# Gated linear attention with routed memories, then expert-choice feed-forward layer

A Trainium2 kernel in raw Bass, and a series of changes to it. Each change is traced through the code, then its result is given.

The kernel normalises 4,096 tokens and runs gated linear attention over 24 groups of 512 rows: 8 shared groups and 16 groups of routed rows loaded from `x_c`. TensorE puts gate, key, query and value products in PSUM banks 4 to 7 and scores, chunk updates and outputs in banks 0 to 3; ScalarE copies results to SBUF, and VectorE forms decays, masked scores and chunk states. The TensorE loop is skewed by one group: iteration `g` begins group `g` and finishes group `g - 1`. Afterwards eight experts each take 512 rows, which GpSimd gathers by indirect DMA into three `xe` slots and later scatters with an add into the output. Each engine follows its own instruction stream, and counting semaphores order the streams.

## The inputs

The reference program's inputs, by name, type and shape:

~~~text
L0_attn_x: float32 [8, 512, 256]
L0_attn_w_gate: float32 [256, 4]
L0_attn_w_q: float32 [256, 128]
L0_attn_w_k: float32 [4, 256, 128]
L0_attn_w_v: float32 [4, 256, 256]
L0_attn_w_gk1: float32 [4, 256, 16]
L0_attn_w_gk2: float32 [4, 16, 128]
L0_attn_b_gk: float32 [4, 128]
L0_attn_w_ks: float32 [256, 128]
L0_attn_w_vs: float32 [256, 256]
L0_attn_w_gk1s: float32 [256, 16]
L0_attn_w_gk2s: float32 [16, 128]
L0_attn_b_gks: float32 [128]
L0_attn_w_g: float32 [256, 256]
L0_attn_w_o: float32 [256, 256]
L0_attn_norm_w: float32 [64]
L0_ffn_Ws: float32 [256, 8]
L0_ffn_bs: float32 [8]
L0_ffn_W1: float32 [8, 256, 1024]
L0_ffn_b1: float32 [8, 1024]
L0_ffn_W2: float32 [8, 1024, 256]
L0_ffn_b2: float32 [8, 256]
~~~

## The kernel

This version passes the check below. Parts that the changes do not touch are left out, as marked.

~~~python
from contextlib import ExitStack
import concourse.bass as bass
from concourse import mybir
F32 = mybir.dt.float32
BF16 = mybir.dt.bfloat16
I32 = mybir.dt.int32
ALU = mybir.AluOpType
ACT = mybir.ActivationFunctionType
AX = mybir.AxisListType
P = 128
B, S, D = 8, 512, 256
NT = B * S // P
TB = S // P
NH, HDK, HDV = 4, 32, 64
M, CAP = 4, 256
LOW = 16
NS = M + 1
SHARED = M
CH = 64
NCH = S // CH
NSH = B
NG = NSH + B * M * CAP // S
MROWS = M * CAP
GATED = 1360.0
E, F = 8, 1024
POOL_DIGITS = 12
NW = 4
KTOP = B * S // E
JT = KTOP // P
FT = F // P
GN = 16.0
EPS = 1e-5
ARENA = 16 * 1024
OUT_OF_RANGE = float(1 << 20)
def pieces(g):
    if g < NSH:
        return ((SHARED, 0, S),)
    m = 2 * ((g - NSH) % 2)
    return ((m, 0, CAP), (m + 1, CAP, S))
def routed(b):
    if b < B - 1:
        return range(max(b - 3, 0), b - 2)
    return range(b - 3 if b == B - 1 else b - 2, min(b - 1, B))
def build(nc, x, w_gate, w_q, w_k, w_v, w_gk1, w_gk2, b_gk, w_ks, w_vs, w_gk1s, w_gk2s, b_gks, w_g, w_o,
          norm_w, Ws, bs, W1, b1, W2, b2, out):
    xf = x.rearrange("b s d -> (b s) d")
    outf = out.rearrange("b s d -> (b s) d")
    x_c = [nc.dram_tensor(f"x_c{b}", (MROWS, D), F32, kind="Internal").ap() for b in range(B)]
    o_s = nc.dram_tensor("o_s", (B * S, D), F32, kind="Internal").ap()
    o_m = [nc.dram_tensor(f"o_m{b}", (MROWS, D), F32, kind="Internal").ap() for b in range(B)]
    x_p = nc.dram_tensor("x_p", (B * S, D + E), F32, kind="Internal").ap()
    with ExitStack() as ctx:
        def sb(name, shape, dt=F32):
            return ctx.enter_context(nc.sbuf_tensor(name, shape, dt))
        def sem(name):
            return ctx.enter_context(nc.semaphore(name))
        def sems(name, n):
            return [sem(f"{name}{i}") for i in range(n)]
        attn = ctx.enter_context(nc.psum_tensor("attn", [P, 4, 512], F32))
        flat = [ctx.enter_context(nc.psum_tensor(f"bank{i}", [P, 512], F32)) for i in range(4, 8)]
# ... lines 61 to 105 left out
        arena_at = [0]
        def carve(shape, dt=F32, of=None):
            n = 1
            for d in shape[1:]:
# ... lines 110 to 195 left out
        idxc = sb("idxc", [P, 2, 16], I32)
        idxs = sb("idxs", [P, E, JT], I32)
        xT_flat = xT[:, :, :, :].rearrange("p b k s -> p (b k s)")
        gs_flat = gs[:, :, :].rearrange("p t d -> p (t d)")
        w_room = [at[:, 4096 * h:4096 * h + 4096] for at in (xT_flat, gs_flat) for h in range(2)]
        w1s = [r[:, 0:2 * F].rearrange("p (k f) -> p k f", k=2) for r in w_room]
        w2s = [r[:, 2 * F:2 * F + FT * D].rearrange("p (f d) -> p f d", f=FT) for r in w_room]
        ht = big[:, :].rearrange("p (r f t) -> p r f t", r=2, f=FT)
        arena_at[0] = 0
        xe = dv("xe", [P, 3, JT, D + E])
        xet = dv("xet", [P, 2, 2, KTOP])
        yb = dv("yb", [P, JT, D])
        ye = dv("ye", [P, 2, JT, D])
        c_step = sem("c_step")
        c_dve = sem("c_dve")
        wg_in = sem("wg_in")
        w_in = sem("w_in")
        wl_in = sem("wl_in"); w_tp = sem("w_tp"); w_t = sem("w_t"); w_mm = sem("w_mm"); w_z = sem("w_z")
        w_in2 = sem("w_in2")
        zero_st = sem("zero_st")
        x_in = sems("x_in", 4)
        a_st = sem("a_st"); a_mv = sem("a_mv"); a_lnv = sem("a_lnv"); a_rstd = sem("a_rstd")
        a_xn = sem("a_xn")
        a_tp = sem("a_tp"); a_xt = sem("a_xt"); a_g = sem("a_g"); a_eg = sem("a_eg")
        a_lg = sem("a_lg"); a_1 = sem("a_1"); a_2 = sem("a_2"); a_3 = sem("a_3"); a_gs = sem("a_gs")
        r_step = sem("r_step"); r_sub = sem("r_sub"); r_exp = sem("r_exp"); r_rout = sem("r_rout")
# ... lines 222 to 240 left out
        s_step = sem("s_step"); s_sub = sem("s_sub"); s_exp = sem("s_exp"); s_p8 = sem("s_p8"); p8_st = sem("p8_st")
        s_tp = sem("s_tp")
        s_bit = sem("s_bit"); s_cand2 = sem("s_cand2"); s_cmp = sem("s_cmp"); s_cnt = sem("s_cnt")
        s_four = sem("s_four"); s_add = sem("s_add"); s_cand = sem("s_cand"); s_base = sem("s_base")
        s_incl = sem("s_incl"); s_offs = sem("s_offs"); s_place = sem("s_place"); s_back = sem("s_back")
        s_digit = sem("s_digit"); s_oh = sem("s_oh"); s_idx = sem("s_idx"); s_idxc = sem("s_idxc")
        idx_in = sems("idx_in", E)
        b1_t = sem("b1_t"); b1_c = sem("b1_c")
        e_w = sems("e_w", NW); e_x = sems("e_x", 3)
        e_tp = sem("e_tp")
        e_xt = sem("e_xt")
        e_h = sem("e_h"); e_gl = sem("e_gl")
        e_y = sem("e_y"); e_yb = sem("e_yb"); e_ye = sem("e_ye")
        e_st = sem("e_st")
        block = ctx.enter_context(nc.Block())
        @block.gpsimd
        def _(pool):
            done = [0]
            def step(ins):
                done[0] += 1
                ins.then_inc(c_step, 1)
                pool.wait_ge(c_step, done[0])
            def select(ap, pattern, base, mult, op=ALU.is_ge, fill=0.0):
                step(nc.gpsimd.affine_select(out=ap, in_=ap, compare_op=op, fill=fill, base=base,
                                             pattern=pattern, channel_multiplier=mult))
# ... lines 266 to 294 left out
            assert done[0] == CONST_STEPS, done[0]
            pool.wait_ge(c_dve, 2)
            nc.gpsimd.tensor_copy(below[:, :], same[:, :]).then_inc(c_step, 1)
            pool.wait_ge(c_step, CONST_STEPS + 1)
            nc.gpsimd.affine_select(out=below[:, :], in_=below[:, :], compare_op=ALU.is_ge, fill=0.0, base=-1,
                                    pattern=[[1, P]], channel_multiplier=-1).then_inc(c_step, 1)
            pool.wait_ge(r_idx, 4)
            pool.wait_ge(zero_st, 16 * B)
            for b in range(B):
                for j in range(TB):
# ... lines 305 to 309 left out
            for q in range(B // 2):
                pool.wait_ge(scat[q], 16 * 4 * TB)
            for b in range(B):
                pool.wait_ge(d_st[0], 16 * (NSH // 2 + 1 + b))
                pool.wait_ge(d_st[1], 16 * (NSH // 2 + 1 + b))
                if b >= 4:
                    pool.wait_ge(f_oa, b - 3)
                for j in range(TB):
                    for k in range(2):
                        t = b * TB + j
                        nc.gpsimd.indirect_dma_start(
                            og[:, b % 4, k, j, :], None, o_m[b],
                            bass.IndirectOffsetOnAxis(gidx[:, k, t:t + 1], 0),
                            bounds_check=MROWS - 1, oob_is_err=False).then_inc(f_g[b % 4], 16)
            et = lambda a: a.rearrange("p (e t) -> p e t", e=E)
            pool.wait_ge(s_digit, 1)
            for c in range(POOL_DIGITS):
                ins = nc.gpsimd.tensor_scalar(oha[:, :, c, :], et(digit_bf[:, 0, :]), float(c), None, ALU.is_equal)
            ins.then_inc(s_oh, 1)
            pool.wait_ge(p8_st, 32)
            for r in range(2):
                pool.wait_ge(xp_st[r], 16 * B // 2)
                pool.wait_ge(out_st[r], 16 * B // 2)
            def gather(e):
                pool.wait_ge(idx_in[e], 16)
                if e >= 3:
                    pool.wait_ge(e_tp, 2 * (e - 2))
                    pool.wait_ge(e_ye, JT * (e - 2))
                for j in range(JT):
                    nc.gpsimd.indirect_dma_start(
                        xe[:, e % 3, j, :], None, x_p, bass.IndirectOffsetOnAxis(idxs[:, e, j:j + 1], 0),
                        bounds_check=B * S - 1, oob_is_err=False).then_inc(e_x[e % 3], 16)
            gather(0)
            gather(1)
            gather(2)
            for e in range(E):
                if e:
                    pool.wait_ge(e_st, 16 * JT * e)
                for j in range(JT):
                    pool.wait_ge(e_ye, JT * e + j + 1)
                    nc.gpsimd.indirect_dma_start(
                        outf, bass.IndirectOffsetOnAxis(idxs[:, e, j:j + 1], 0), ye[:, e % 2, j, :], None,
                        bounds_check=B * S - 1, oob_is_err=True, compute_op=ALU.add).then_inc(e_st, 16)
                if e + 3 < E:
                    gather(e + 3)
            pool.wait_ge(e_st, 16 * JT * E)
        @block.sync
        def _(sp):
            def load_x(b):
                if b >= 4:
                    sp.wait_ge(a_xn, TB * (b - 3))
                sp.dma_start(xa[:, b % 4, :, :],
                             xf[S * b:S * b + S, :].rearrange("(t p) d -> p t d", p=P)).then_inc(x_in[b % 4], 16)
            for b in range(4):
                load_x(b)
            kp = lambda w: w.rearrange("(k p) n -> p k n", p=P)
            sp.dma_start(wq[:, :, :], kp(w_q)).then_inc(w_in, 16)
            for m in range(NS):
                sp.dma_start(wk[:, m, :, :], kp(w_ks if m == SHARED else w_k[m])).then_inc(w_in, 16)
                sp.dma_start(wv[:, m, :, :], kp(w_vs if m == SHARED else w_v[m])).then_inc(w_in, 16)
            for b in range(4, B):
                load_x(b)
# ... lines 372 to 380 left out
            def load_group(g):
                n = g - NSH
                sp.wait_ge(scat[n // 4], 16 * 4 * TB)
                if n >= 2:
                    sp.wait_ge(d_xp, 2 * (n - 2) + 2)
                else:
                    sp.wait_ge(d_v, 2 * 2)
                rows = x_c[n // 2][S * (n % 2):S * (n % 2) + S, :]
                sp.dma_start(xin[:, n % 2, :, :], rows.rearrange("(t p) d -> p t d", p=P)).then_inc(d_in[n % 2], 16)
            def store_group(g):
                sp.wait_ge(d_ob, g + 1)
                n = g - NSH
                rows = o_s[S * g:S * g + S, :] if g < NSH else o_m[n // 2][S * (n % 2):S * (n % 2) + S, :]
                sp.dma_start(rows.rearrange("(t p) d -> p t d", p=P), ob[:, g % 2, :, :]).then_inc(d_st[g % 2], 16)
            for g in range(NG + 2):
                if g >= 2:
# ... lines 397 to 399 left out
            def load_osh(b):
                if b >= 3:
                    sp.wait_ge(f_oa, b - 2)
                sp.dma_start(osh[b % 3], o_s[S * b:S * b + S, :].rearrange("(t p) d -> p t d", p=P))\
                    .then_inc(f_sh[b % 3], 16)
            def load_xr(b):
                if b >= 2:
                    sp.wait_ge(f_x1, 2 * (b - 1))
                sp.dma_start(xr[:, b % 2, :, :], xf[S * b:S * b + S, :].rearrange("(t p) d -> p t d", p=P))\
                    .then_inc(x_re[b % 2], 16)
            for r in range(2):
                sp.wait_ge(d_st[r], 16 * (NG // 2))
            load_osh(0)
            load_osh(1)
# ... lines 414 to 429 left out
            def load_w(e):
                if e == 2:
                    sp.wait_ge(e_tp, 2)
                if e >= NW:
                    sp.wait_ge(e_y, JT * (e - NW + 1))
                sp.dma_start(w1s[e % NW], W1[e].rearrange("(k p) f -> p k f", p=P)).then_inc(e_w[e % NW], 16)
                sp.dma_start(w2s[e % NW], W2[e].rearrange("(f p) d -> p f d", p=P)).then_inc(e_w[e % NW], 16)
# ... lines 437 to 443 left out
            for e in range(E):
                sp.dma_start(idxs[:, e, :], idxc[32 * (e % 4):32 * (e % 4) + 32, e // 4, :]
                             .rearrange("p (l j) -> p l j", j=JT)).then_inc(idx_in[e], 16)
            for e in range(2, E):
                load_w(e)
        @block.scalar
        def _(act):
# ... lines 451 to 467 left out
            for i, n in ((0, 4), (1, 4), (2, 2)):
                nc.scalar.activation(tiles[0:LOW, 4 * i:4 * i + n, :],
                                     bank[4 + i][0:LOW, 0:P * n].rearrange("p (m n) -> p m n", m=n),
                                     ACT.Copy).then_inc(w_t, 1)
            nc.scalar.activation(bcol[:, :], bank[7][:, 0:NS], ACT.Copy).then_inc(w_t, 1)
            act.wait_ge(w_mm, 1)
            tiles = wz[:, :, :, :].rearrange("p m k n -> p (m k) n")
            for i, n in ((0, 4), (1, 4), (2, 2)):
                nc.scalar.activation(tiles[:, 4 * i:4 * i + n, :],
                                     bank[4 + i][:, 0:P * n].rearrange("p (m n) -> p m n", m=n),
                                     ACT.Copy).then_inc(w_z, 1)
            def a_copy(t, j):
                act.wait_ge(a_tp, t + 1)
                nc.scalar.activation(xT[:, t // TB, :, P * (t % TB):P * (t % TB) + P],
                                     bank[j % 2][:, 0:D].rearrange("p (k t) -> p k t", k=2),
                                     ACT.Copy).then_inc(a_xt, 1)
            def a_slot(b_std, b_tile):
                if b_std is not None:
# ... lines 486 to 505 left out
            for b in range(1, B):
                a_slot(b, b - 1)
            a_slot(None, B - 1)
            act.wait_ge(r_sub, 1)
            nc.scalar.activation(rt[1][:, :, :], rt[0][:, :, :], ACT.Exp).then_inc(r_exp, 1)
            def rows_in(g, k):
                n = g - NSH
                act.wait_ge(d_xp, 2 * n + k + 1)
                act.wait_ge(d_v, 2 * (g - 2) + 2)
                nc.scalar.activation(xt[:, n % 2, k, :], bank[4], ACT.Copy).then_inc(d_xt, 1)
            def values(g, h):
                act.wait_ge(d_v, 2 * g + h + 1)
                if g >= 2:
                    act.wait_ge(d_o, g - 1)
                nc.scalar.activation(vv[:, g % 2, 2 * h:2 * h + 2, :],
                                     bank[7].rearrange("p (j d) -> p j d", j=2), ACT.Copy).then_inc(d_vs, 1)
            for g in range(NG + 2):
                if g >= 2:
                    n = g - 2
                    act.wait_ge(d_o, n + 1)
                    if n >= 2:
                        act.wait_ge(d_st[n % 2], 16 * (n // 2))
                    nc.scalar.activation(ob[:, n % 2, :, :].rearrange("p j (h v) -> p h j v", h=NH),
                                         attn[:, :, 0:TB * HDV].rearrange("p h (j v) -> p h j v", j=TB),
                                         ACT.Copy).then_inc(d_ob, 1)
                if 1 <= g <= NG:
                    n = g - 1
                    act.wait_ge(d_kp, n + 1)
                    if n >= 1:
                        act.wait_ge(d_u, n)
                    nc.scalar.activation(kt[:, :, :].rearrange("p (i j) c -> p i j c", i=2),
                                         attn[:, 2:4, 256:512].rearrange("p i (j c) -> p i j c", j=2),
                                         ACT.Copy).then_inc(d_kt, 1)
                if g < NG:
                    act.wait_ge(d_y, g + 1)
                    if g >= 1:
                        act.wait_ge(d_g, g)
# ... lines 543 to 547 left out
                    values(g, 0)
                    if NSH <= g + 1 < NG:
                        rows_in(g + 1, 0)
                    values(g, 1)
# ... lines 552 to 561 left out
            def squares(b):
                act.wait_ge(f_oa, b + 1)
                nc.scalar.activation(osq[:, :, :], oa[:, :, :], ACT.Square).then_inc(f_sq, 1)
            def head_rstd(b):
                act.wait_ge(f_hs, b + 1)
                nc.scalar.activation(hl[:, :], hs[:, :], ACT.Ln, bias=epst[:, 0:1], scale=1.0 / HDV)\
                    .then_inc(f_hl, 1)
                act.wait_ge(f_hl, b + 1)
                nc.scalar.activation(hr[:, :], hl[:, :], ACT.Exp, scale=-0.5).then_inc(f_hr, 1)
            def row_rstd(b):
                act.wait_ge(f_mv, b * TB + TB)
                nc.scalar.activation(lnv[:, :], mv[:, :, 1], ACT.Ln, bias=epst[:, 0:1]).then_inc(f_lnv, 1)
                act.wait_ge(f_lnv, b + 1)
                nc.scalar.activation(rstd[:, :], lnv[:, :], ACT.Exp, scale=-0.5).then_inc(f_rstd, 1)
            def norm2(b):
                act.wait_ge(f_shift, b + 1)
                if b >= 2:
                    act.wait_ge(xp_st[b % 2], 16 * (b // 2))
                    act.wait_ge(f_tp2, 2 * b - 2)
                for j in range(TB):
                    nc.scalar.activation(xn2[:, b % 2, j, :], x1[:, b % 2, j, :], ACT.Identity,
                                         bias=shift[:, j:j + 1], scale=rstd[:, j:j + 1]).then_inc(f_xn2, 1)
            def out_t(b):
                for k in range(2):
                    act.wait_ge(f_tp, 2 * b + k + 1)
                    nc.scalar.activation(ont[:, k, :], bank[k][:, :], ACT.Copy).then_inc(f_ont, 1)
            def norm_t(b):
                if b == 0:
                    for r in range(2):
                        act.wait_ge(d_st[r], 16 * (NG // 2))
                for k in range(2):
                    act.wait_ge(f_tp2, 2 * b + k + 1)
                    nc.scalar.activation(xn2t[:, k, :], bank[4 + k][:, :], ACT.Copy).then_inc(f_xt2, 1)
            for b in range(B + 3):
                if b < B:
# ... lines 597 to 609 left out
            act.wait_ge(b1_t, 1)
            nc.scalar.activation(b1c[:, :], bank[7][:, 0:E * FT], ACT.Copy).then_inc(b1_c, 1)
            act.wait_ge(b1_c, 1)
            def rows_t(e, r):
                for k in range(2):
                    act.wait_ge(e_tp, 2 * e + k + 1)
                    nc.scalar.activation(xet[:, r, k, :], bank[k][:, :], ACT.Copy).then_inc(e_xt, 1)
            def e_slot(e, r, first, last, col):
                if not first:
                    act.wait_ge(e_y, JT * (e - 1))
                for f in range(FT):
                    act.wait_ge(e_h, FT * e + f + 1)
                    nc.scalar.activation(ht[:, r, f, :], bank[2 + f % 4][:, :], ACT.Gelu_apprx_tanh,
                                         bias=b1c[:, col(f)]).then_inc(e_gl, 1)
                    if f == 3 and not last:
                        rows_t(e + 1, 1 - r)
# ... lines 626 to 629 left out
        def _(dve):
            def norm_tiles(src, dst, b, st_sem, mv_sem, rs_sem, xn_sem):
                for j in range(TB):
                    nc.vector.bn_stats(st6[:, j, :], src(j)).then_inc(st_sem, 1)
                dve.wait_ge(st_sem, b * TB + TB)
                nc.vector.memset(held[:, :], 0.0)
                for j in range(TB):
                    nc.vector.bn_aggr(mv[:, j, :], st6[:, j, :]).then_inc(mv_sem, 1)
                dve.wait_ge(rs_sem, b + 1)
                for j in range(TB):
                    nc.vector.tensor_scalar(dst(j), src(j), mv[:, j, 0:1], rstd[:, j:j + 1],
                                            ALU.subtract, ALU.mult).then_inc(xn_sem, 1)
# ... lines 642 to 652 left out
            def norm_a(b):
                dve.wait_ge(x_in[b % 4], 16 * (b // 4 + 1))
                norm_tiles(lambda j: xa[:, b % 4, j, :], lambda j: xn[:, b * TB + j, :], b,
                           a_st, a_mv, a_rstd, a_xn)
# ... lines 657 to 662 left out
            dve.wait_ge(c_step, CONST_STEPS)
            nc.vector.tensor_scalar(lane[:, :], lane[:, :], E - 1, None, ALU.bitwise_and).then_inc(c_dve, 1)
            dve.wait_ge(c_dve, 1)
            nc.vector.tensor_scalar(same[:, :], lane[:, :], 0.0, None, ALU.is_equal).then_inc(c_dve, 1)
            done = [0]
            def step(ins):
                done[0] += 1
                ins.then_inc(r_step, 1)
                dve.wait_ge(r_step, done[0])
# ... lines 672 to 695 left out
            def room():
                dve.wait_ge(r_suf, 1)
                suf = bank[0][:, 0:NT * M].rearrange("p (t m) -> p t m", m=M)
                step(nc.vector.tensor_scalar(rt[0][:, :, :], suf, float(CAP - 1), None, ALU.is_le))
                lastr = lastrow[:, :, :, :].rearrange("p b j m -> p (b j) m")
                step(nc.vector.tensor_tensor(rt[1][:, :, :], lastr, suf, ALU.subtract))
                nc.vector.memset(held[:, :], 0.0).then_inc(r_read, 1)
# ... lines 703 to 715 left out
            def chained(ins):
                chain[0] += 1
                ins.then_inc(d_chain, 1)
                dve.wait_ge(d_chain, chain[0])
# ... lines 720 to 732 left out
            def masked(g):
                dve.wait_ge(d_s, g + 1)
                if g >= 1:
                    dve.wait_ge(d_o, g)
                nc.vector.copy_predicated(
                    am[:, :, :, :],
                    causal[:, :].bitcast(I32).unsqueeze(1).unsqueeze(1).to_broadcast([P, NH, TB, CH]),
                    attn[:, :, 0:TB * CH].rearrange("p h (j t) -> p h j t", j=TB)).then_inc(d_am, 1)
            def gate_log(g):
                dve.wait_ge(d_soft, 3 * g + 3)
                nc.vector.scalar_tensor_tensor(ybuf[:, :], ybuf[:, :], 0.0, zln[:, :], ALU.min, ALU.subtract)\
                    .then_inc(d_g, 1)
# ... lines 745 to 762 left out
            def decay(g):
# ... lines 764 to 767 left out
                mid = cum_c[:, :, CH // 2 - 1:CH // 2]
                nc.vector.tensor_tensor(eq_c, cum_c, mid.to_broadcast([P, NCH, CH]), ALU.subtract).then_inc(d_decay, 1)
                dve.wait_ge(d_decay, 3 * g + 2)
                if g >= 1:
                    dve.wait_ge(d_f, g)
                nc.vector.tensor_tensor(fd[:, 0:NCH - 1].unsqueeze(2), eq_c[:, 0:NCH - 1, CH - 1:CH],
                                        cum_c[:, 1:NCH, CH // 2 - 1:CH // 2], ALU.add).then_inc(d_fd, 1)
                nc.vector.tensor_scalar(eq_c[:, :, 0:CH // 2], eq_c[:, :, 0:CH // 2], GATED, None, ALU.min)\
                    .then_inc(d_decay, 1)
                dve.wait_ge(d_decay, 3 * g + 3)
                nc.vector.tensor_scalar(ek[:, :], eq[:, :], -GATED, None, ALU.max).then_inc(d_hi, 1)
            def decayed(g):
                dve.wait_ge(d_ek, g + 1)
                dve.wait_ge(d_k, g + 1)
                if g >= 1:
                    dve.wait_ge(d_s, g)
                nc.vector.tensor_tensor(kd[:, :], bank[5], ek[:, :], ALU.mult).then_inc(d_kd, 1)
                dve.wait_ge(d_eq, g + 1)
                dve.wait_ge(d_q, g + 1)
                if g >= 2:
                    dve.wait_ge(d_o, g - 1)
                nc.vector.scalar_tensor_tensor(qd[:, g % 2, :], bank[6], float(HDK) ** -0.5, eq[:, :],
                                               ALU.mult, ALU.mult).then_inc(d_qd, 1)
# ... lines 791 to 823 left out
            def head_squares(b):
                dve.wait_ge(f_sq, b + 1)
                nc.vector.tensor_reduce(hs[:, :], osq[:, :, :].rearrange("p j (h v) -> p (j h) v", h=NH),
                                        AX.X, ALU.add).then_inc(f_hs, 1)
# ... lines 828 to 838 left out
            def residual(b):
                if b >= 2:
                    dve.wait_ge(out_st[b % 2], 16 * (b // 2))
                dve.wait_ge(x_re[b % 2], 16 * (b // 2 + 1))
                for q in range(2):
                    dve.wait_ge(f_y, 2 * b + q + 1)
                    nc.vector.tensor_tensor(x1[:, b % 2, 2 * q:2 * q + 2, :],
                                            bank[2 + q][:, :].rearrange("p (j d) -> p j d", j=2),
                                            xr[:, b % 2, 2 * q:2 * q + 2, :], ALU.add).then_inc(f_x1, 1)
            def row_stats(b):
                dve.wait_ge(f_x1, 2 * b + 2)
                if b:
                    dve.wait_ge(f_xn2, TB * b)
                for j in range(TB):
                    nc.vector.bn_stats(st6[:, j, :], x1[:, b % 2, j, :]).then_inc(f_st, 1)
                dve.wait_ge(f_st, b * TB + TB)
                for j in range(TB):
                    nc.vector.bn_aggr(mv[:, j, :], st6[:, j, :]).then_inc(f_mv, 1)
            def norm_shift(b):
                dve.wait_ge(f_rstd, b + 1)
                nc.vector.scalar_tensor_tensor(shift[:, :], mv[:, :, 0], -1.0, rstd[:, :], ALU.mult, ALU.mult)\
                    .then_inc(f_shift, 1)
            def router(b):
                dve.wait_ge(f_l, b + 1)
                nc.vector.tensor_tensor(l8[:, b * TB:b * TB + TB, :],
                                        bank[6 + b % 2][:, 0:TB * E].rearrange("p (j e) -> p j e", e=E),
                                        bsb[:, :].unsqueeze(1).to_broadcast([P, TB, E]), ALU.add).then_inc(f_l8, 1)
            dve.wait_ge(w_in2, 16 * 5)
            for b in range(B + 4):
# ... lines 868 to 882 left out
            def sstep(ins):
                done[0] += 1
                ins.then_inc(s_step, 1)
                dve.wait_ge(s_step, done[0])
# ... lines 887 to 955 left out
            sstep(nc.vector.tensor_scalar(et(posi[:, :]), bank[2][:, 0:NT * E].rearrange("p (t e) -> p e t", e=E),
                                          -1.0, None, ALU.add))
            sstep(nc.vector.tensor_scalar(digit[:, 0, :], posi[:, :], 4, None, ALU.arith_shift_right))
            sstep(nc.vector.tensor_scalar(digit[:, 1, :], posi[:, :], 15, None, ALU.bitwise_and))
            nc.vector.tensor_copy(digit_bf[:, :, :], digit[:, :, :]).then_inc(s_digit, 1)
            dve.wait_ge(s_digit, 1)
# ... lines 962 to 964 left out
                nc.vector.scalar_tensor_tensor(ohb[:, :, 16 + c, :], et(digit_bf[:, 1, :]), float(c),
                                               et(tile_no[:, :]), ALU.is_equal, ALU.mult)
            for c in range(POOL_DIGITS, 32):
                ins = nc.vector.tensor_scalar(oha[:, :, c, :], et(digit_bf[:, 0, :]), float(c), None, ALU.is_equal)
            ins.then_inc(s_oh, 1)
            dve.wait_ge(s_idx, 1)
            sstep(nc.vector.tensor_copy(cidx[:, :, :], bank[3][:, 0:256].rearrange("p (g c) -> p g c", g=2)))
            for e in range(4):
                q = slice(32 * e, 32 * e + 32)
                nc.vector.scalar_tensor_tensor(idxc[q, :, :], cidx[q, :, 32 * e + 16:32 * e + 32], float(P),
                                               cidx[q, :, 32 * e:32 * e + 16], ALU.mult, ALU.add)\
                    .then_inc(s_idxc, 1)
            for e in range(E):
                r = e % 2
                if e:
                    dve.wait_ge(e_ye, JT * e)
                for j in range(JT):
                    n = JT * e + j
                    dve.wait_ge(e_y, n + 1)
                    nc.vector.tensor_tensor(yb[:, j, :], bank[6 + j % 2][:, 0:D], b2b[:, e, :], ALU.add)\
                        .then_inc(e_yb, 1)
                    dve.wait_ge(e_yb, n + 1)
                    if e >= 2 and j == 0:
                        dve.wait_ge(e_st, 16 * JT * (e - 1))
                    nc.vector.tensor_scalar(ye[:, r, j, :], yb[:, j, :], xe[:, e % 3, j, D + e:D + e + 1], None,
                                            ALU.mult).then_inc(e_ye, 1)
        @block.tensor
        def _(pe):
            pe.wait_ge(c_step, FIRST_STEPS)
            pe.wait_ge(wl_in, 16 * 9)
            for i in range(2 * NS):
                nc.tensor.transpose(bank[4 + i // 4][0:LOW, P * (i % 4):P * (i % 4) + P], w1r[:, i // 2, i % 2, :],
                                    ident[:, :])
            nc.tensor.transpose(bank[7][:, 0:NS], brow[0:NS, :], ident[0:NS, 0:NS]).then_inc(w_tp, 1)
            pe.wait_ge(w_t, 3)
            for i in range(2 * NS):
                ins = nc.tensor.matmul(bank[4 + i // 4][:, P * (i % 4):P * (i % 4) + P], w1t[0:LOW, i // 2, i % 2, :],
# ... lines 1002 to 1004 left out
            def a_transpose(t):
                pe.wait_ge(a_xn, t + 1)
                if t >= 2:
                    pe.wait_ge(a_xt, t - 1)
                for k in range(2):
                    ins = nc.tensor.transpose(bank[t % 2][:, P * k:P * k + P], xn[:, t, P * k:P * k + P],
                                              ident[:, :])
                ins.then_inc(a_tp, 1)
            def a_product(t):
                pe.wait_ge(a_xt, t + 1)
                if t >= 2:
                    pe.wait_ge(a_3, t - 1)
                for k in range(2):
                    ins = nc.tensor.matmul(bank[2 + t % 2][:, 0:D + M], xT[:, t // TB, k, P * (t % TB):P * (t % TB) + P], wgg[:, k, :],
                                           start=(k == 0), stop=(k == 1))
                ins.then_inc(a_g, 1)
# ... lines 1021 to 1027 left out
            pe.wait_ge(w_z, 3)
            def mm(out_, l, r, a=True, z=True):
                return nc.tensor.matmul(out_, l, r, start=a, stop=z, skip_group_check=True)
            def columns(g, k, lo, hi):
                return xT[:, g, k, lo:hi] if g < NSH else xt[:, (g - NSH) % 2, k, lo:hi]
            def channels(dst, w, g):
                for m, lo, hi in pieces(g):
                    for k in range(2):
                        ins = mm(dst[:, lo:hi], w(m)[:, k, :], columns(g, k, lo, hi), k == 0, k == 1)
                return ins
            def gate(g):
                if g >= NSH:
                    pe.wait_ge(d_xt, 2 * (g - NSH) + 2)
                if g >= 1:
                    pe.wait_ge(d_y, g)
                channels(bank[4], lambda m: wz[:, m, :, :], g).then_inc(d_z, 1)
            def keys(g):
                if g >= 1:
                    pe.wait_ge(d_kd, g)
                channels(bank[5], lambda m: wk[:, m, :, :], g).then_inc(d_k, 1)
            def queries(g):
                if g >= 1:
                    pe.wait_ge(d_qd, g)
                channels(bank[6], lambda m: wq[:, :, :], g).then_inc(d_q, 1)
            def values(g, h):
                if g or h:
                    pe.wait_ge(d_vs, 2 * g + h)
                for j in (2 * h, 2 * h + 1):
                    m = [p[0] for p in pieces(g) if p[1] <= P * j < p[2]][0]
                    for k in range(2):
                        ins = mm(bank[7][:, D * (j % 2):D * (j % 2) + D], columns(g, k, P * j, P * j + P),
                                 wv[:, m, k, :], k == 0, k == 1)
                ins.then_inc(d_v, 1)
            def rows_t(g, k):
                n = g - NSH
                if k == 0:
                    pe.wait_ge(d_in[n % 2], 16 * (n // 2 + 1))
                    pe.wait_ge(d_y, g)
                else:
                    pe.wait_ge(d_xt, 2 * n + 1)
                for j in range(TB):
                    ins = nc.tensor.transpose(bank[4][:, P * j:P * j + P], xin[:, n % 2, j, P * k:P * k + P],
                                              ident[:, :])
                ins.then_inc(d_xp, 1)
            def keys_t(g):
                pe.wait_ge(d_kd, g + 1)
                if g >= 1:
                    pe.wait_ge(d_ob, g)
                for j in range(TB):
                    ins = nc.tensor.transpose(bank[2 + j // 2][:, 256 + P * (j % 2):256 + P * (j % 2) + P],
                                              kd[:, P * j:P * j + P], ident[:, :])
                ins.then_inc(d_kp, 1)
            def scores(g):
                pe.wait_ge(d_qd, g + 1)
                pe.wait_ge(d_kt, g + 1)
                for j in range(TB):
                    for c in range(2):
                        for lo in (0, CH // 2):
                            s = slice(P * j + CH * c + lo, P * j + CH * c + lo + CH // 2)
                            t = slice(P * j + CH * c + lo, P * j + CH * c + CH)
                            to = slice(CH * c + lo, CH * c + lo + CH // 2)
                            for h in range(NH):
                                r = slice(HDK * h, HDK * h + HDK)
                                ins = mm(bank[h][to, CH * j + lo:CH * j + CH], kd[r, s], qd[r, g % 2, t])
                ins.then_inc(d_s, 1)
            def updates(g):
                pe.wait_ge(d_am, g + 1)
                pe.wait_ge(d_vs, 2 * g + 2)
                ends = [hi // CH - 1 for _, _, hi in pieces(g)]
                for j in range(TB):
                    for h in range(NH):
                        for c in range(2):
                            if 2 * j + c in ends:
                                continue
                            s = slice(CH * c, CH * c + CH)
                            r = slice(HDK * h, HDK * h + HDK)
                            ins = mm(bank[c][r, 256 + CH * j:256 + CH * j + CH], kt[s, j, r],
                                     vv[s, g % 2, j, HDV * h:HDV * h + HDV])
                ins.then_inc(d_u, 1)
            def outputs(g):
                pe.wait_ge(d_t, g + 1)
                heads = [lo // CH for _, lo, _ in pieces(g)]
                opened = set()
                for j in range(TB):
                    for c in range(2):
                        n = 2 * j + c
                        if n in heads:
                            continue
                        t = slice(CH * n, CH * n + CH)
                        for h in range(NH):
                            r = slice(HDK * h, HDK * h + HDK)
                            mm(bank[h][CH * c:CH * c + CH, HDV * j:HDV * j + HDV], qd[r, g % 2, t], tst[r, n, :],
                               (c, h) not in opened, False)
                            opened.add((c, h))
                for j in range(TB):
                    for i in range(NH):
                        for c in range(2):
                            h = (i + 2 * c) % NH
                            s = slice(CH * c, CH * c + CH)
                            ins = mm(bank[h][s, HDV * j:HDV * j + HDV], am[s, h, j, :],
                                     vv[s, g % 2, j, HDV * h:HDV * h + HDV], False, True)
                ins.then_inc(d_o, 1)
            def counts():
                pe.wait_ge(r_rout, 1)
                cnt = bank[0][:, 0:NT * M]
                rflat = rt[8][:, :, :].rearrange("p t m -> p (t m)")
                nc.tensor.matmul(cnt, after[:, :], rflat, start=True, stop=False, skip_group_check=True)
                r4 = rflat.rearrange("p (b j m) -> p b j m", b=B, m=M)
                c4 = cnt.rearrange("p (b j m) -> p b j m", b=B, m=M)
                for d in range(1, TB):
                    ins = nc.tensor.matmul(c4[:, :, 0:TB - d, :], ones[:, :], r4[:, :, d:TB, :], start=False,
                                           stop=(d == TB - 1), skip_group_check=True)
                ins.then_inc(r_suf, 1)
            for g in range(NG + 1):
                if g < NG:
                    gate(g)
                if g >= 1:
                    keys_t(g - 1)
                if g < NG:
                    keys(g)
                if g == 1:
                    pe.wait_ge(r_read, 1)
                if g >= 1:
                    scores(g - 1)
                if g < NG:
                    queries(g)
                if g >= 1:
                    updates(g - 1)
                if g < NG:
                    values(g, 0)
                    if g == 0:
                        counts()
                    if NSH <= g + 1 < NG:
                        rows_t(g + 1, 0)
                    values(g, 1)
                    if NSH <= g + 1 < NG:
                        rows_t(g + 1, 1)
                if g >= 1:
                    outputs(g - 1)
            pe.wait_ge(d_ob, NG)
            pe.wait_ge(w_in2, 16 * 5)
            def project(b):
                pe.wait_ge(f_on2, b + 1)
                for k in range(2):
                    if b:
                        pe.wait_ge(f_ont, 2 * b)
                    for j in range(TB):
                        ins = nc.tensor.transpose(bank[k][:, P * j:P * j + P], on2[:, j, P * k:P * k + P],
# ... lines 1176 to 1213 left out
            with pe.Fori(0, 15) as i:
                pe.wait_ge(s_cmp, i + 1)
                mm(bank[1][:, 0:3], same[:, :], reached[:, :]).then_inc(s_cnt, 1)
            pe.wait_ge(s_incl, 2)
            pe.wait_ge(c_step, CONST_STEPS + 2)
            mm(bank[1][:, 4:6], below[:, :], incl[:, :, NT * E - 1:NT * E].rearrange("p k a -> p (k a)"))
            mm(bank[1][:, 6:7], same[:, :], incl[:, 0, NT * E - 1:NT * E]).then_inc(s_offs, 1)
            pe.wait_ge(s_place, 1)
            for h in range(2):
# ... lines 1223 to 1234 left out
            def rows_t(e):
                pe.wait_ge(e_x[e % 3], 16 * JT * (e // 3 + 1))
                if e >= 1:
                    pe.wait_ge(e_xt, 2 * e)
                if e >= 2:
                    pe.wait_ge(e_h, FT * (e - 1))
                for k in range(2):
                    for j in range(JT):
                        ins = nc.tensor.transpose(bank[k][:, P * j:P * j + P], xe[:, e % 3, j, P * k:P * k + P],
                                                  ident[:, :])
                    ins.then_inc(e_tp, 1)
# ... lines 1246 to 1257 left out
            def output(e, r):
                pe.wait_ge(e_gl, FT * e + FT)
                for j in range(JT):
                    n = JT * e + j
                    if n >= 2:
                        pe.wait_ge(e_yb, n - 1)
                    for f in range(FT):
                        ins = mm(bank[6 + j % 2][:, 0:D], ht[:, r, f, P * j:P * j + P], w2s[e % NW][:, f, :],
                                 f == 0, f == FT - 1)
                    ins.then_inc(e_y, 1)
            rows_t(0)
            hidden(0, 0)
# ... lines 1270 to 1273 left out
CONST_STEPS = 27
FIRST_STEPS = 4
W_IN = 1 + 2 * NS
_INS = ['x', 'w_gate', 'w_q', 'w_k', 'w_v', 'w_gk1', 'w_gk2', 'b_gk', 'w_ks', 'w_vs', 'w_gk1s', 'w_gk2s', 'b_gks',
        'w_g', 'w_o', 'norm_w']
_INS = ['L0_attn_' + n for n in _INS] + ['L0_ffn_' + n for n in ['Ws', 'bs', 'W1', 'b1', 'W2', 'b2']]
_OUTS = [((B, S, D), 'float32')]
def kernel(**inputs):
# ... lines 1282 to 1287 left out
    for name in _INS:
        a = _np.ascontiguousarray(inputs[name])
        arrays[f"in_{name}_dram"] = a
        args.append(nc.dram_tensor(f"in_{name}_dram", a.shape, _mybir.dt.from_np(a.dtype), kind="ExternalInput").ap())
    for i, (shape, dtype) in enumerate(_OUTS):
        dt = _mybir.dt.from_np(_np.dtype(dtype))
        args.append(nc.dram_tensor(f"out_{i}_dram", shape, dt, kind="ExternalOutput").ap())
# ... lines 1295 to 1299 left out
~~~

## The check

Each version is built for the chip and then run in the instruction-level simulator with its race detector on. The run must end, and the outputs must be finite and agree with the reference within bounds. A version can fail by a data race (a PSUM bank conflict among them), a semaphore race, a deadlock, NaN or inf, wrong values, a read of memory that it has not written, or a refusal by the build. The simulator fills memory that was never written with NaN and refuses most reads of bytes that still belong to an earlier tile.

## Change 1, to the kernel above

~~~diff
--- before.py
+++ after.py
@@ -1,4 +1,5 @@
 from contextlib import ExitStack
+from itertools import product
 import concourse.bass as bass
 from concourse import mybir
 F32 = mybir.dt.float32
@@ -37,6 +38,9 @@
         return ((SHARED, 0, S),)
     m = 2 * ((g - NSH) % 2)
     return ((m, 0, CAP), (m + 1, CAP, S))
+def half(c, h):
+    at = c if h < 2 else 1 - c
+    return slice(CH * at, CH * at + CH)
 def routed(b):
     if b < B - 1:
         return range(max(b - 3, 0), b - 2)
@@ -525,9 +529,13 @@
                     act.wait_ge(d_o, n + 1)
                     if n >= 2:
                         act.wait_ge(d_st[n % 2], 16 * (n // 2))
-                    nc.scalar.activation(ob[:, n % 2, :, :].rearrange("p j (h v) -> p h j v", h=NH),
-                                         attn[:, :, 0:TB * HDV].rearrange("p h (j v) -> p h j v", j=TB),
-                                         ACT.Copy).then_inc(d_ob, 1)
+                    rows = ob[:, n % 2, :, :].rearrange("p j (h v) -> p h j v", h=NH)
+                    heads = attn[:, :, 0:TB * HDV].rearrange("p h (j v) -> p h j v", j=TB)
+                    nc.scalar.activation(rows[:, 0:2, :, :], heads[:, 0:2, :, :], ACT.Copy)
+                    for c in range(2):
+                        ins = nc.scalar.activation(rows[CH * c:CH * c + CH, 2:4, :, :],
+                                                   heads[half(c, 2), 2:4, :, :], ACT.Copy)
+                    ins.then_inc(d_ob, 1)
                 if 1 <= g <= NG:
                     n = g - 1
                     act.wait_ge(d_kp, n + 1)
@@ -1116,15 +1124,14 @@
                         t = slice(CH * n, CH * n + CH)
                         for h in range(NH):
                             r = slice(HDK * h, HDK * h + HDK)
-                            mm(bank[h][CH * c:CH * c + CH, HDV * j:HDV * j + HDV], qd[r, g % 2, t], tst[r, n, :],
+                            mm(bank[h][half(c, h), HDV * j:HDV * j + HDV], qd[r, g % 2, t], tst[r, n, :],
                                (c, h) not in opened, False)
                             opened.add((c, h))
                 for j in range(TB):
-                    for i in range(NH):
-                        for c in range(2):
-                            h = (i + 2 * c) % NH
+                    for i in range(2):
+                        for c, h in ((0, i), (1, 3 - i), (1, 1 - i), (0, 2 + i)):
                             s = slice(CH * c, CH * c + CH)
-                            ins = mm(bank[h][s, HDV * j:HDV * j + HDV], am[s, h, j, :],
+                            ins = mm(bank[h][half(c, h), HDV * j:HDV * j + HDV], am[s, h, j, :],
                                      vv[s, g % 2, j, HDV * h:HDV * h + HDV], False, True)
                 ins.then_inc(d_o, 1)
             def counts():
@@ -1151,16 +1158,18 @@
                     scores(g - 1)
                 if g < NG:
                     queries(g)
-                if g >= 1:
+                lead = NSH <= g + 1 < NG
+                if g >= 1 and not lead:
                     updates(g - 1)
                 if g < NG:
                     values(g, 0)
                     if g == 0:
                         counts()
-                    if NSH <= g + 1 < NG:
+                    if lead:
+                        updates(g - 1)
                         rows_t(g + 1, 0)
                     values(g, 1)
-                    if NSH <= g + 1 < NG:
+                    if lead:
                         rows_t(g + 1, 1)
                 if g >= 1:
                     outputs(g - 1)
~~~

Heads 2 and 3 swap partition halves in `outputs`, the copy into `ob` is split into three activations, and for lead groups `updates(g - 1)` moves behind `values(g, 0)`. Two things are to be checked: whether the `ob` activations return every half that `half(c, h)` placed to its own rows, and whether the single `d_ob` increment covers all three activations for `store_group` and `keys_t`.

`half(c, h)` is partitions 64c to 64c + 63 for heads 0 and 1 and the opposite half for heads 2 and 3. In `outputs` both products of a chunk write `bank[h][half(c, h), ...]`, and the list `((0, i), (1, 3 - i), (1, 1 - i), (0, 2 + i))` over `i` = 0, 1 names each of the eight pairs once. The first activation copies heads 0 and 1 straight. The other two read `heads[half(c, 2), 2:4, :, :]` into `rows[CH * c:CH * c + CH, 2:4, :, :]`, so each half returns to its own rows.

The increment sits on the third activation. Each activation streams 2 × 4 × 64 = 512 elements per lane, and the PSUM page of the Trainium skill calls ScalarE's queue strict FIFO, so `d_ob` rises once per group, after all three. `store_group` still waits for `g + 1` and `keys_t` for `g`.

The moved `updates(g - 1)` waits for `d_am` at g and `d_vs` at 2g; `values(g, 0)`, now ahead of it, waits only for `d_vs` at 2g. The move adds no wait.

Verdict: it passes the check.

Result: the version passed the check.

## Change 2, on top of change 1

~~~diff
--- before.py
+++ after.py
@@ -210,6 +210,7 @@
         xet = dv("xet", [P, 2, 2, KTOP])
         yb = dv("yb", [P, JT, D])
         ye = dv("ye", [P, 2, JT, D])
+        gcol = dv("gcol", [P, E, JT])
         c_step = sem("c_step")
         c_dve = sem("c_dve")
         wg_in = sem("wg_in")
@@ -254,7 +255,7 @@
         e_tp = sem("e_tp")
         e_xt = sem("e_xt")
         e_h = sem("e_h"); e_gl = sem("e_gl")
-        e_y = sem("e_y"); e_yb = sem("e_yb"); e_ye = sem("e_ye")
+        e_gc = sem("e_gc"); e_y = sem("e_y"); e_yb = sem("e_yb"); e_ye = sem("e_ye")
         e_st = sem("e_st")
         block = ctx.enter_context(nc.Block())
         @block.gpsimd
@@ -338,15 +339,16 @@
                 pool.wait_ge(idx_in[e], 16)
                 if e >= 3:
                     pool.wait_ge(e_tp, 2 * (e - 2))
-                    pool.wait_ge(e_ye, JT * (e - 2))
+                    pool.wait_ge(e_gc, e - 2)
                 for j in range(JT):
                     nc.gpsimd.indirect_dma_start(
                         xe[:, e % 3, j, :], None, x_p, bass.IndirectOffsetOnAxis(idxs[:, e, j:j + 1], 0),
                         bounds_check=B * S - 1, oob_is_err=False).then_inc(e_x[e % 3], 16)
-            gather(0)
-            gather(1)
-            gather(2)
+            for e in range(5):
+                gather(e)
             for e in range(E):
+                if e + 5 < E:
+                    gather(e + 5)
                 if e:
                     pool.wait_ge(e_st, 16 * JT * e)
                 for j in range(JT):
@@ -354,8 +356,6 @@
                     nc.gpsimd.indirect_dma_start(
                         outf, bass.IndirectOffsetOnAxis(idxs[:, e, j:j + 1], 0), ye[:, e % 2, j, :], None,
                         bounds_check=B * S - 1, oob_is_err=True, compute_op=ALU.add).then_inc(e_st, 16)
-                if e + 3 < E:
-                    gather(e + 3)
             pool.wait_ge(e_st, 16 * JT * E)
         @block.sync
         def _(sp):
@@ -982,8 +982,15 @@
                 nc.vector.scalar_tensor_tensor(idxc[q, :, :], cidx[q, :, 32 * e + 16:32 * e + 32], float(P),
                                                cidx[q, :, 32 * e:32 * e + 16], ALU.mult, ALU.add)\
                     .then_inc(s_idxc, 1)
+            def gate_column(e):
+                dve.wait_ge(e_x[e % 3], 16 * JT * (e // 3 + 1))
+                nc.vector.tensor_copy(gcol[:, e, :].unsqueeze(2), xe[:, e % 3, :, D + e:D + e + 1]).then_inc(e_gc, 1)
+            gate_column(0)
+            gate_column(1)
             for e in range(E):
                 r = e % 2
+                if e + 2 < E:
+                    gate_column(e + 2)
                 if e:
                     dve.wait_ge(e_ye, JT * e)
                 for j in range(JT):
@@ -992,9 +999,11 @@
                     nc.vector.tensor_tensor(yb[:, j, :], bank[6 + j % 2][:, 0:D], b2b[:, e, :], ALU.add)\
                         .then_inc(e_yb, 1)
                     dve.wait_ge(e_yb, n + 1)
+                    if j == 0:
+                        dve.wait_ge(e_gc, e + 1)
                     if e >= 2 and j == 0:
                         dve.wait_ge(e_st, 16 * JT * (e - 1))
-                    nc.vector.tensor_scalar(ye[:, r, j, :], yb[:, j, :], xe[:, e % 3, j, D + e:D + e + 1], None,
+                    nc.vector.tensor_scalar(ye[:, r, j, :], yb[:, j, :], gcol[:, e, j:j + 1], None,
                                             ALU.mult).then_inc(e_ye, 1)
         @block.tensor
         def _(pe):
~~~

Gate columns are copied from `xe` into a new `gcol`, `e_gc` replaces `e_ye` as the gather's wait, and gathers are issued five experts ahead of the scatters. Two things are to be checked: whether the `e_tp` and `e_gc` waits of `gather(e + 5)` can be met before expert `e`'s scatter is issued, and whether every reader of an `xe` slot has finished before its refill.

In the loop only `gather(5)`, `gather(6)` and `gather(7)` remain, ahead of scatters 0, 1 and 2. `gather(e + 5)` needs `e_tp` at 2(e + 3), which is `rows_t(e + 2)`, and `e_gc` at e + 3, which is `gate_column(e + 2)`. VectorE issues `gate_column(e + 2)` at the head of iteration `e`. For `e` up to 2 only iterations 0 and 1 lie before it, and `if e >= 2 and j == 0` gives those no `e_st` wait. Scatter `e` first holds VectorE in iteration e + 2, and through `e_yb` it holds TensorE in `output(e + 2)`. That call consumes what `rows_t(e + 2)` feeds, so the transposes stand ahead of it. Both counts arrive without scatter `e`.

An `xe` slot has two readers. The transposes raise `e_tp` twice per expert. `gate_column` raises `e_gc` once, after waiting for the full `e_x` count of its own gather. The `ye` product now reads `gcol`, behind `dve.wait_ge(e_gc, e + 1)`. `gather(e)` reuses the slot of expert e - 3 and waits for 2(e - 2) and e - 2, exactly both of that expert's readers.

Verdict: it passes the check.

Result: the version passed the check.

## Change 3, on top of change 1

~~~diff
--- before.py
+++ after.py
@@ -1088,15 +1088,18 @@
             def scores(g):
                 pe.wait_ge(d_qd, g + 1)
                 pe.wait_ge(d_kt, g + 1)
-                for j in range(TB):
-                    for c in range(2):
-                        for lo in (0, CH // 2):
-                            s = slice(P * j + CH * c + lo, P * j + CH * c + lo + CH // 2)
-                            t = slice(P * j + CH * c + lo, P * j + CH * c + CH)
-                            to = slice(CH * c + lo, CH * c + lo + CH // 2)
-                            for h in range(NH):
-                                r = slice(HDK * h, HDK * h + HDK)
-                                ins = mm(bank[h][to, CH * j + lo:CH * j + CH], kd[r, s], qd[r, g % 2, t])
+                ranges = (range(TB), range(2), range(2), range(NH))
+                if g % 2:
+                    blocks = [(j, c, lo, h) for j, h, c, lo in product(*ranges[0:1], ranges[3], *ranges[1:3])]
+                else:
+                    blocks = [(j, c, lo, h) for lo, j, c, h in product(ranges[2], *ranges[0:2], ranges[3])]
+                for j, c, lo, h in blocks:
+                    lo = lo * CH // 2
+                    s = slice(P * j + CH * c + lo, P * j + CH * c + lo + CH // 2)
+                    t = slice(P * j + CH * c + lo, P * j + CH * c + CH)
+                    to = slice(CH * c + lo, CH * c + lo + CH // 2)
+                    r = slice(HDK * h, HDK * h + HDK)
+                    ins = mm(bank[h][to, CH * j + lo:CH * j + CH], kd[r, s], qd[r, g % 2, t])
                 ins.then_inc(d_s, 1)
             def updates(g):
                 pe.wait_ge(d_am, g + 1)
~~~

`scores` builds a list of its blocks with `product` and issues the same matmuls in one order for odd groups and another for even groups. Two things are to be checked: whether `blocks` names every combination of `j`, `c`, `lo` and `h` exactly once in both parities, and whether the `d_s` increment on the last matmul covers all the earlier ones in either order.

Both branches take a product over ranges of 4, 2, 2 and 4. The odd branch draws `j, h, c, lo` from lengths 4, 4, 2, 2, and the even branch draws `lo, j, c, h` from lengths 2, 4, 2, 4. Each unpacks in the order in which it draws and stores `(j, c, lo, h)`, so each list holds 4 · 4 · 2 · 2 = 64 different tuples. `lo = lo * CH // 2` turns 0 and 1 into 0 and 32, and the expressions for `s`, `t`, `to` and `r` are those of the nested loops. Every block is issued once, with the same operands and target.

The increment on `d_s` sits on the last matmul, which in both orders is `j` = 3, `c` = 1, `h` = 3, `lo` = 32. The TensorE page of the Trainium skill states that matmuls start and complete in program order, so this one finishes after the other 63, and `masked` waits for it. Each `mm` opens its own group by the default `a=True`, which clears written bits and leaves data. No block accumulates on another, so the order changes no value.

Verdict: it passes the check.

Result: the version passed the check.

## Change 4, on top of change 3

~~~diff
--- before.py
+++ after.py
@@ -1127,7 +1127,7 @@
                         t = slice(CH * n, CH * n + CH)
                         for h in range(NH):
                             r = slice(HDK * h, HDK * h + HDK)
-                            mm(bank[h][half(c, h), HDV * j:HDV * j + HDV], qd[r, g % 2, t], tst[r, n, :],
+                            mm(bank[h][CH * c:CH * c + CH, HDV * j:HDV * j + HDV], qd[r, g % 2, t], tst[r, n, :],
                                (c, h) not in opened, False)
                             opened.add((c, h))
                 for j in range(TB):
~~~

The `qd` by `tst` matmuls in `outputs` write partitions `CH * c:CH * c + CH` for every head, while the `am` by `vv` matmuls keep `half(c, h)`. Two things are to be checked: whether both products of one chunk land in the same partitions of `bank[h]` for heads 2 and 3, and whether the `ob` copy's `half(c, 2)` reads the rows that both products form.

Take a chunk 2j + c of head 2 or 3. Its `qd` by `tst` product is now written to partitions `CH * c:CH * c + CH`, columns 64j to 64j + 63. Its `am` by `vv` product goes to `half(c, h)`, which for these heads is the other 64 partitions, in the same columns and without a start flag. For `c` = 0 that is partitions 0 to 63 against 64 to 127. Heads 0 and 1 agree; in heads 2 and 3 each region collects the state term of one chunk, if that chunk has one, and the within-chunk term of its neighbour.

The `ob` copy fills chunk `c` from `half(c, 2)`, the place of the `am` term. It returns that term plus the state term of chunk 2j + 1 - c. In a shared group chunk 0, which has no state term, receives chunk 1's, and chunk 1 receives none.

Both halves of every bank are still opened before the `am` matmuls, and every increment and wait count is unchanged, so the run ends with finite numbers. Two of the four heads carry a neighbouring chunk's state in all 24 groups, and `ob` stores those sums as the attention result.

Verdict: it gives wrong values.

Result: the version gave wrong values.

~~~text
output 0 (8, 512, 256): relative error 2.440e-02 (under 2e-2 is asked for); farthest at (7, 328, 207): 1.2676913738250732 for 0.5677767395973206
~~~
